# A change to a kernel

A Trainium2 kernel in raw Bass. Each change is traced through the code before it is run; then its result is given, and at the end why.

## The inputs

From the reference program:

~~~python
kernel_name = 'mk_seq_postln_d2_jaxref_r8_1ad02a'
~~~

The reference program's inputs, by name, type and shape:

~~~text
L0_attn_x: float32 [4, 512, 256]
L0_attn_Wq: float32 [256, 256]
L0_attn_Wk: float32 [256, 256]
L0_attn_Wv: float32 [256, 256]
L0_attn_Wo: float32 [256, 256]
L0_attn_Wb: float32 [256, 16]
L0_ffn_amp_w: float32 [256, 256]
L0_ffn_amp_b: float32 [256]
L0_ffn_ph_w: float32 [256, 256]
L0_ffn_ph_b: float32 [256]
L0_ffn_ent_w: float32 [2, 256, 1024]
L0_ffn_ent_b: float32 [2, 1024]
L0_ffn_ent_pw: float32 [2, 1024, 256]
L0_ffn_ent_pb: float32 [2, 256]
L0_ffn_path_w: float32 [2, 2, 256, 256]
L0_ffn_path_b: float32 [2, 2, 256]
L0_ffn_phase: float32 [2, 2, 256]
L0_ffn_ln3_g: float32 [2, 256]
L0_ffn_ln3_b: float32 [2, 256]
L0_ffn_ln4_g: float32 [2, 256]
L0_ffn_ln4_b: float32 [2, 256]
L1_attn_c_attn_w: float32 [288, 256]
L1_attn_c_attn_b: float32 [288]
L1_attn_c_proj_w: float32 [256, 256]
L1_attn_c_proj_b: float32 [256]
L1_ffn_Wg: float32 [256, 8]
L1_ffn_W: float32 [8, 256, 256]
L1_ffn_b: float32 [8, 256]
~~~

## The kernel

This version passes the check below. Parts that the changes do not touch are left out, as marked.

~~~python
import itertools
from contextlib import ExitStack
import numpy as np
import concourse.bass as bass
from concourse import mybir
ALU = mybir.AluOpType
ACT = mybir.ActivationFunctionType
AX = mybir.AxisListType
F32 = mybir.dt.float32
BF16 = mybir.dt.bfloat16
I32 = mybir.dt.int32
P = 128
B, N, D, H = 4, 512, 256, 16
HD = D // H
KD = D // P
R = 32
NT = N // R
G4 = 4
NG = NT // G4
# ... lines 20 to 25 left out
E = 8
# ... lines 27 to 32 left out
    def sem(name):
        held.append(nc.alloc_semaphore(prefix + name))
        return held[-1]
    return sem
def bcast(ap, dims):
    return bass.AP(tensor=ap.tensor, offset=ap.offset, ap=[list(ap.ap[0])] + [list(d) for d in dims])
def rows_bcast(dram, offset, n):
    return bass.AP(tensor=dram.tensor, offset=dram.offset + offset, ap=[[0, P], [1, n]])
def heads_stored(eng, g, i):
    eng.wait_ge(g.q_st[i], 16 * NG // 2)
    eng.wait_ge(g.k_st[i], 16 * 4 * NG // 2)
def phase_qkv(nc, g):
    with ExitStack() as ctx:
        sb = lambda n, s, d=F32: ctx.enter_context(nc.sbuf_tensor(n, s, d))
        sem = semaphores(nc, ctx, "")
        WC = 3 * D + H
        w = sb("l0_wqkvb", [P, KD, WC])
        xT = sb("l0_xT", [P, G4, KD, P])
# ... lines 51 to 57 left out
        ld_x, ld_w, ld_i, ld_c = [sem(f"x_loaded{q}") for q in range(NG)], sem("w_loaded"), sem("identity_loaded"), sem("rope_loaded")
# ... lines 59 to 64 left out
        ps = g.ps
# ... lines 66 to 72 left out
        def _(sp):
            def load_x(q):
                for b in range(B):
                    sp.dma_start(g.X[R * b:R * b + R, G4 * q:G4 * q + G4, :], x_d[b, P * q:P * q + P].rearrange("(c i) d -> i c d", i=R)).then_inc(ld_x[q], 16)
            sp.dma_start(g.idf[:, :], g.ident_d).then_inc(ld_i, 16)
# ... lines 78 to 83 left out
            for q in range(NG):
                if q == LAST:
                    sp.wait_ge(beta_ok, 2 * NG)
# ... lines 87 to 93 left out
        def _(act):
# ... lines 95 to 97 left out
            def transposed(c):
# ... lines 99 to 101 left out
                nc.scalar.copy(xT[:, c % G4, :, :], ps[:, c % 2, 0:KD * P].rearrange("p (k m) -> p k m", k=KD)).then_inc(xT_sb, 1)
            def rows(c):
# ... lines 104 to 106 left out
                nc.scalar.copy(qk[:, c % 8, :], ps[:, 2 + c % 2, :]).then_inc(qk_sb, 1)
            def k_operands(c):
                q, o = c // G4, c % G4 * R
                act.wait_ge(kT_ps, c + 1)
                nc.scalar.copy(g.KT[:, :, c, :], ps[:, 6, :].rearrange("p (g m) -> p g m", g=HG)).then_inc(kk_sb, 1)
                if q >= 2 and c % G4 == 0:
                    act.wait_ge(g.k_st[q % 2], 16 * 4 * (q // 2))
                nc.scalar.copy(QKT[q % 2][:, 4:8, :, o:o + R], ps[:, 6, :].rearrange("p (x b i) -> p x b i", x=4, b=B)).then_inc(kk_sb, 1)
            def exp(q):
                be = g.beta[:, q * G4:(q + 1) * G4, :]
                act.wait_ge(v_sb, (q + 1) * G4)
                nc.scalar.activation(be, be, ACT.Exp, scale=-1.0).then_inc(bexp, 1)
# ... lines 119 to 122 left out
            def k_rows(q):
                act.wait_ge(kn_ok, q + 1)
                nc.scalar.copy(g.VK[:, q * G4:(q + 1) * G4, :, HD:2 * HD], g.KBP[:, q * G4:(q + 1) * G4, :, 0:HD]).then_inc(kr_ok, 1)
# ... lines 126 to 140 left out
            act.wait_ge(kk_sb, 2 * G4 * NG)
# ... lines 142 to 151 left out
        def key_rows(eng, engine, q):
# ... lines 153 to 156 left out
            engine.tensor_tensor(g.KBP[:, gs, :, 0:HD], kv, bcast(ss[:, :, :], [[H, G4], [1, H], [0, HD]]), ALU.mult).then_inc(kn_ok, 1)
            eng.wait_ge(kn_ok, q + 1)
            eng.wait_ge(beta_ok, 2 * q + 2)
            engine.tensor_tensor(g.KBP[:, gs, :, HD:2 * HD], g.KBP[:, gs, :, 0:HD], bcast(g.beta[:, gs, :], [[H, G4], [1, H], [0, HD]]), ALU.mult).then_inc(kb_ok, 1)
        @block.vector
        def _(dve):
# ... lines 163 to 169 left out
            def q_operands(c):
# ... lines 171 to 174 left out
                nc.vector.tensor_copy(QKT[q % 2][:, 0:4, :, o:o + R], ps[:, 7, :].rearrange("p (x b i) -> p x b i", x=4, b=B)).then_inc(qt_sb, 1)
# ... lines 176 to 190 left out
            def beta_steps(q):
                be = g.beta[:, q * G4:(q + 1) * G4, :]
                dve.wait_ge(bexp, q + 1)
                nc.vector.tensor_scalar(be, be, 0.5, 0.5, ALU.mult, ALU.add).then_inc(beta_ok, 1)
                dve.wait_ge(beta_ok, 2 * q + 1)
                nc.vector.reciprocal(be, be).then_inc(beta_ok, 1)
            def keys(q):
# ... lines 198 to 202 left out
                nc.vector.reciprocal(ss[:, :, :], ss[:, :, :]).then_inc(rs_ok, 1)
# ... lines 204 to 289 left out
def phase_delta(nc, g):
    ps = g.ps
    UW = g.KT
    NV, NB2 = 4, 2 * NT
    with ExitStack() as both:
        sb = lambda n, s, d=F32: both.enter_context(nc.sbuf_tensor(n, s, d))
# ... lines 296 to 298 left out
        eye, own = sb("slot_eye_and_minus_one", [P, HD + 1]), sb("own_columns", [P, 2, B * HD])
        delta_blocks(nc, g, ps, UW, VC, IS, eye, own)
        delta_scan(nc, g, ps, UW, VA, VC, IS, eye, own, NV, NB2)
def delta_blocks(nc, g, ps, UW, VC, IS, eye, own):
    with ExitStack() as ctx:
        sb = lambda n, s, d=F32: ctx.enter_context(nc.sbuf_tensor(n, s, d))
        sem = semaphores(nc, ctx, "")
# ... lines 306 to 309 left out
        tmp = sb("update", [P, 64 * H2])
# ... lines 311 to 381 left out
        def _(dve):
# ... lines 383 to 389 left out
            for x in range(2):
                dve.wait_ge(l_ok[x], 16 * 2 * B)
                for j in range(0, CH, 4):
                    lj = L[:, x, j:j + 4, :, j + 1:]
                    nc.vector.tensor_tensor(lj, lj, bcast(bl[:, j:j + 4, H2 * x:H2 * x + H2], [[H, 4], [1, H2], [0, CH - 1 - j]]), ALU.mult).then_inc(la_ok, 1)
# ... lines 395 to 413 left out
        def _(act):
            for u in range(2 * NP):
# ... lines 416 to 418 left out
                for b in range(2, B):
                    diagonal(nc.scalar.copy, u, b).then_inc(at_ok[1], 1)
# ... lines 421 to 423 left out
            for u in range(NP):
                act.wait_ge(uw_ps, u + 1)
                uw_rows(nc.scalar.copy, u).then_inc(uw_ok[1], 1)
# ... lines 427 to 430 left out
            for u in range(NP + 1, 2 * NP, 2):
                act.wait_ge(uw_ps, u + 1)
                uw_rows(nc.scalar.copy, u).then_inc(uw_ok[1], 1)
# ... lines 434 to 436 left out
        def _(pool):
# ... lines 438 to 449 left out
            for f in range(2):
                nc.gpsimd.tensor_copy(IS[:, f, :, :, :].rearrange("p q b e -> p (q b) e"), bcast(eye[:, :], [[0, 2 * B], [1, HD]])).then_inc(start_ok, 1)
# ... lines 452 to 454 left out
        def _(sp):
# ... lines 456 to 473 left out
            sp.dma_start(own[:, :, :].rearrange("p i n -> p (i n)"), g.chain_d[:, HD + 1:]).then_inc(ld, 16)
# ... lines 475 to 480 left out
def delta_scan(nc, g, ps, UW, VA, VC, IS, eye, own, NV, NB2):
    with ExitStack() as ctx:
        sem = semaphores(nc, ctx, "")
# ... lines 484 to 511 left out
        def _(dve):
# ... lines 513 to 518 left out
            for s in range(NB2):
# ... lines 520 to 522 left out
                for f in range(2):
# ... lines 524 to 526 left out
                    nc.vector.tensor_tensor(VA[:, s % NV, f, :, :, :, :].rearrange("p j q b e -> p j q (b e)"), ps[:, 4 * f:4 * f + 4, 0:2 * WB].rearrange("p j (q n) -> p j q n", q=2),
                                            bcast(own[:, s % 2, :], [[0, 4], [0, 2], [1, WB]]), ALU.mult).then_inc(vn_ok[f], 1)
# ... lines 529 to 561 left out
        def _(sp):
            sp.dma_start(g.maskq[:, :], g.maskq_d).then_inc(mask_ld, 16)
            for c in range(NT):
                for b in range(B):
                    sp.wait_ge(vc_ok, B * c + b + 1)
                    sp.dma_start(g.VN[R * (c % 4):R * (c % 4) + R, b, c // 4, :], VC[R * b:R * b + R, c % 2, :, :].rearrange("p h e -> p (h e)")).then_inc(vc_out[c % 2], 16)
# ... lines 568 to 593 left out
def phase_attention(nc, g, name, OT, QT, KT, streamed, max_row, va):
    with ExitStack() as ctx:
        sb = lambda n, s, d=F32: ctx.enter_context(nc.sbuf_tensor(f"{name}_{n}", s, d))
        sem = semaphores(nc, ctx, f"{name}_")
        ps = g.ps
# ... lines 599 to 602 left out
        zero_ok, row_ps, row_ok = sem("max_rows_zeroed"), sem("score_rows_psum"), sem("row_unit_done")
# ... lines 604 to 619 left out
        def _(pe):
            def scoresT(G, u, i, part):
                b, gq, j = G // HG, G % HG, 2 * (u % 2) + i
                n = 2 * UNITS * G + 2 * u + i
                if part == 0:
                    if n >= 3:
                        pe.wait_ge(x_ok, n - 2)
                    if u == 0 and i == 0:
                        pe.wait_ge(row_ok, ROW_AT[G, UNITS] + 1)
# ... lines 629 to 635 left out
            def rows(G, u, i, part):
                b, gq, j = G // HG, G % HG, 2 * (u % 2) + i
                if part == 0 and i == 0:
                    if ROW_AT[G, u] >= 2:
                        pe.wait_ge(row_ok, ROW_AT[G, u] - 1)
# ... lines 641 to 648 left out
            def maxT(G):
                pe.wait_ge(row_ok, max(ROW_AT[G, UNITS] - 1, ROW_AT[G, UNITS - 1] + 1))
# ... lines 651 to 664 left out
            pe.wait_ge(zero_ok, 1)
# ... lines 666 to 682 left out
        def _(dve):
            nc.vector.memset(mx[:, :, :, :], 0.0).then_inc(zero_ok, 1)
            dve.wait_ge(zero_ok, 1)
            for n, (G, u) in enumerate(ROW_ORDER):
                b, gq = G // HG, G % HG
                dve.wait_ge(row_ps, n + 1)
                if u < UNITS:
                    h0 = 2 * (u % 2)
                    for t, o in ROWS[u]:
                        w = (t + 1) * P
                        for i in range(2):
                            out = mx[:, G % 2, t, SLOT * (h0 + i) + max_row:SLOT * (h0 + i) + max_row + 1]
                            last = nc.vector.tensor_tensor_reduce(out=junk[:, ROW_AT[G, u] % 2, i, o:o + w], in0=ps[:, row_bank(G, u, i), o:o + w], in1=g.maskq[:, N - w:N], scale=-1.0,
                                                                  scalar=3.0e38, op0=ALU.add, op1=ALU.min, accum_out=out)
                    last.then_inc(row_ok, 1)
                else:
                    if G >= 2:
                        dve.wait_ge(e_ps, 2 * UNITS * (G - 1))
                    nc.vector.tensor_tensor(QM[:, G % 2, :], QT(b, gq), ps[:, row_bank(G, UNITS, 0), :], ALU.add).then_inc(row_ok, 1)
        @block.scalar
        def _(act):
            def out_group(G):
                b, gq = G // HG, G % HG
                act.wait_ge(pv_ok, G + 1)
                nc.scalar.copy(OT[:, gq, :, R * b:R * b + R], ps[:, PV_BANK, :].rearrange("p (c i) -> p c i", c=NT)).then_inc(ot_sb, 1)
# ... lines 708 to 728 left out
class LayerNorm:
    def __init__(self, nc, ctx, name, eps):
        self.nc = nc
        sb = lambda n, s: ctx.enter_context(nc.sbuf_tensor(f"{name}_{n}", s, F32))
        sem = semaphores(nc, ctx, f"{name}_")
        self.eps = eps
        self.st, self.mv, self.sd, self.rs = sb("stats", [P, 4, 6]), sb("mean_var", [P, 4, 2]), sb("std", [P, 4, 1]), sb("rstd", [P, 4, 1])
        self.nm, self.nm_ok = sb("neg_mean_rstd", [P, 4, 1]), sem("neg_mean_rstd_ok")
        self.st_ok, self.mv_ok, self.sd_ok, self.rs_ok, self.y_ok = sem("stats_ok"), sem("mean_var_ok"), sem("std_ok"), sem("rstd_ok"), sem("normalized")
    def stats(self, dve, n, x):
        nc, s = self.nc, n % 4
        if n >= 4:
            dve.wait_ge(self.y_ok, n - 3)
        nc.vector.bn_stats(self.st[:, s, :], x).then_inc(self.st_ok, 1)
# ... lines 743 to 750 left out
    def rstd(self, dve, n):
        dve.wait_ge(self.sd_ok, n + 1)
        self.nc.vector.reciprocal(self.rs[:, n % 4, :], self.sd[:, n % 4, :]).then_inc(self.rs_ok, 1)
# ... lines 754 to 758 left out
    def apply_act(self, act, n, out, x):
        s = n % 4
        act.wait_ge(self.nm_ok, n + 1)
        self.nc.scalar.activation(out, x, ACT.Identity, scale=self.rs[:, s, :], bias=self.nm[:, s, :]).then_inc(self.y_ok, 1)
# ... lines 763 to 766 left out
def phase_out_proj(nc, g, OT):
    with ExitStack() as ctx:
        sb = lambda n, s, d=F32: ctx.enter_context(nc.sbuf_tensor(f"l1p_{n}", s, d))
        sem = semaphores(nc, ctx, "l1p_")
        ps = g.ps
        W, bias = g.cpT, g.cpb
        rec, on, onT = sb("inv_sum", [P, 2, H]), sb("heads", [P, 2, D]), sb("headsT", [P, 2, KD, P])
        o_ps, rec_ok, on_ok, t_ps, t_sb, y_ps, u_ok, b_ok = (sem("rows_psum"), sem("inv_sum_ok"), sem("heads_ok"), sem("headsT_psum"), sem("headsT_sbuf"),
                                                           sem("proj_psum"), sem("residual_added"), sem("bias_added"))
        zero, zero_ok = sb("zeros", [P, ZW]), sem("zeros_ok")
        gate_ld, x_ps, x_sb = sem("gate_loaded"), sem("xT_psum"), sem("xT_sbuf")
        ln = LayerNorm(nc, ctx, "l1p", g.eps[:, 0:1])
        block = ctx.enter_context(nc.Block())
        LAG = 7
# ... lines 781 to 793 stand in the diff
        def _(pe):
            def rows(c):
                if c >= 2:
                    pe.wait_ge(on_ok, c - 1)
                for q in range(HG):
                    last = nc.tensor.transpose(ps[:, c % 2, q * P:(q + 1) * P], OT[:, q, c, :], g.idf[:, :])
                last.then_inc(o_ps, 1)
            def headsT(c):
# ... lines 802 to 804 left out
                for k in range(KD):
                    last = nc.tensor.transpose(ps[:, 2 + c % 2, k * P:(k + 1) * P], on[:, c % 2, k * P:(k + 1) * P], g.idf[:, :])
                last.then_inc(t_ps, 1)
            def project(c):
                pe.wait_ge(t_sb, c + 1)
                if c >= 2:
                    pe.wait_ge(u_ok, c - 1)
# ... lines 812 to 814 left out
            def xpose(c):
                pe.wait_ge(ln.y_ok, c + 1)
                if c:
                    pe.wait_ge(x_sb, c)
                for k in range(KD):
                    last = nc.tensor.transpose(ps[:, 6, k * P:(k + 1) * P], g.XR[:, c, k * P:(k + 1) * P], g.idf[:, :])
                last.then_inc(x_ps, 1)
            def logits(c):
# ... lines 823 to 825 left out
                for k in range(KD):
                    last = nc.tensor.matmul(ps[:, 7, c * E:(c + 1) * E], g.xTm[:, c, k, :], g.Wg[:, k, :], start=(k == 0), stop=(k == KD - 1))
# ... lines 828 to 843 left out
        def _(dve):
            def heads(c):
# ... lines 846 to 849 left out
                nc.vector.reciprocal(rec[:, c % 2, :], v[:, :, HD]).then_inc(rec_ok, 1)
                dve.wait_ge(rec_ok, c + 1)
                nc.vector.tensor_tensor(on[:, c % 2, :].rearrange("p (h e) -> p h e", h=H), v[:, :, 0:HD],
                                        bcast(rec[:, c % 2, :], [[1, H], [0, HD]]), ALU.mult).then_inc(on_ok, 1)
            def residual(c):
                dve.wait_ge(y_ps, c + 1)
                dve.wait_ge(b_ok, c + 1)
                nc.vector.tensor_tensor(g.X[:, c, :], g.X[:, c, :], ps[:, 4 + c % 2, 0:D], ALU.add).then_inc(u_ok, 1)
            for c in range(NT + 4):
                if c < NT:
                    heads(c)
                if 4 <= c:
                    ln.rstd(dve, c - 4)
                if 2 <= c < NT + 2:
                    residual(c - 2)
                if 4 <= c:
                    ln.shift(dve, c - 4)
                if 2 <= c < NT + 2:
                    dve.wait_ge(u_ok, c - 1)
                    ln.stats(dve, c - 2, g.X[:, c - 2, :])
                    ln.mean_var(dve, c - 2)
        @block.scalar
        def _(act):
            for c in range(NT + LAG):
                if c < NT:
# ... lines 875 to 877 left out
                    nc.scalar.copy(onT[:, c % 2, :, :], ps[:, 2 + c % 2, 0:KD * P].rearrange("p (k m) -> p k m", k=KD)).then_inc(t_sb, 1)
                if 3 <= c < NT + 3:
                    ln.std(act, c - 3)
                if 5 <= c < NT + 5:
                    ln.apply_act(act, c - 5, g.XR[:, c - 5, 0:D], g.X[:, c - 5, :])
                if c >= LAG:
                    act.wait_ge(x_ps, c - LAG + 1)
                    nc.scalar.copy(g.xTm[:, c - LAG, :, :], ps[:, 6, 0:KD * P].rearrange("p (k m) -> p k m", k=KD)).then_inc(x_sb, 1)
        @block.gpsimd
# ... lines 887 to 893 stand in the diff
    for l in range(2):
        for q in range(2):
            sp.dma_start(g.pw[:, l, q, :, :], d["L0_ffn_path_w"][l, q].rearrange("(k p) n -> p k n", p=P)).then_inc(g.path_ld, 16)
    sp.dma_start(g.Wap[:, :, 0:D], d["L0_ffn_amp_w"].rearrange("(k p) n -> p k n", p=P)).then_inc(g.ffn_ld, 16)
    sp.dma_start(g.Wap[:, :, D:], d["L0_ffn_ph_w"].rearrange("(k p) n -> p k n", p=P)).then_inc(g.ffn_ld, 16)
# ... lines 899 to 905 left out
def load_early_ffn_weights(sp, g):
    d = g.d
    for n, w in VECS:
        v = d["L0_ffn_" + n]
        sp.dma_start(g.vec_rows[VEC0[n]:VEC0[n] + w, :], bass.AP(tensor=v.tensor, offset=v.offset, ap=[[P, w], [1, P]])).then_inc(g.early_ld, 16)
# ... lines 911 to 918 left out
def phase_proj_weights(nc, g, OT):
    KF = 4 * D // P
    with ExitStack() as ctx:
        sb = lambda n, s, d=F32: ctx.enter_context(nc.sbuf_tensor(f"l0p_{n}", s, d))
        sem = semaphores(nc, ctx, "l0p_")
        ps = g.ps
        W = sb("wo", [P, KD, D])
        rec, on, onT = sb("inv_sum", [P, 2, H]), sb("heads", [P, 2, D]), sb("headsT", [P, 2, KD, P])
# ... lines 927 to 936 left out
        o_ps, rec_ok, on_ok, t_ps, t_sb, y_ps, u_ok = (sem("rows_psum"), sem("inv_sum_ok"), sem("heads_ok"), sem("headsT_psum"), sem("headsT_sbuf"), sem("proj_psum"), sem("residual_added"))
# ... lines 938 to 940 left out
        ln = LayerNorm(nc, ctx, "l0p", g.eps[:, 0:1])
# ... lines 942 to 957 left out
        def _(pe):
            def rows(c):
                if c >= 2:
                    pe.wait_ge(on_ok, c - 1)
                for q in range(HG):
                    last = nc.tensor.transpose(ps[:, c % 2, q * P:(q + 1) * P], OT[:, q, c, :], g.idf[:, :])
                last.then_inc(o_ps, 1)
            def project(c):
# ... lines 966 to 968 left out
                if c >= 2:
                    pe.wait_ge(u_ok, c - 1)
# ... lines 971 to 973 left out
            def tile(c):
# ... lines 975 to 979 left out
                for k in range(KD):
                    last = nc.tensor.transpose(ps[:, 2 + c % 2, k * P:(k + 1) * P], on[:, c % 2, k * P:(k + 1) * P], g.idf[:, :])
# ... lines 982 to 988 left out
            def columns():
                pe.wait_ge(g.early_ld, 16 * EARLY_LOADS)
                nc.tensor.transpose(bank("cols")[:, 0:NVEC], g.vec_rows[0:NVEC, :], g.idf[0:NVEC, 0:NVEC]).then_inc(w_ps, 1)
# ... lines 992 to 1003 left out
            def ent_product(l, m):
# ... lines 1005 to 1009 left out
                nc.tensor.matmul(o[:, m * P:(m + 1) * P], g.idf[:, :], g.idf[:, :], start=False, stop=True).then_inc(w_ps, 1)
# ... lines 1011 to 1137 left out
        def _(dve):
            def heads(c):
# ... lines 1140 to 1143 left out
                nc.vector.reciprocal(rec[:, c % 2, :], hv[:, :, HD]).then_inc(rec_ok, 1)
                dve.wait_ge(rec_ok, c + 1)
                nc.vector.tensor_tensor(on[:, c % 2, :].rearrange("p (h e) -> p h e", h=H), hv[:, :, 0:HD], bcast(rec[:, c % 2, :], [[1, H], [0, HD]]), ALU.mult).then_inc(on_ok, 1)
            def tile(c):
                if 4 <= c:
                    ln.rstd(dve, c - 4)
                if 2 <= c < NT + 2:
                    dve.wait_ge(y_ps, c - 1)
                    nc.vector.tensor_tensor(g.X[:, c - 2, :], g.X[:, c - 2, :], ps[:, 4 + c % 2, 0:D], ALU.add).then_inc(u_ok, 1)
# ... lines 1153 to 1156 left out
                if 2 <= c < NT + 2:
                    dve.wait_ge(u_ok, c - 1)
# ... lines 1159 to 1167 left out
            def step(ins):
                n[0] += 1
                ins.then_inc(mod_st, 1)
                dve.wait_ge(mod_st, n[0])
# ... lines 1172 to 1192 left out
            def path_weights(l):
                o = ready(f"mod{l}")
                dve.wait_ge(g.path_ld, 16 * 4)
                nc.vector.tensor_tensor(pw[:, l, 0, :, :], pw[:, l, 0, :, :], bcast(o[:, 0:D], [[0, KD], [1, D]]), ALU.mult).then_inc(path_st, 1)
                nc.vector.tensor_tensor(pw[:, l, 1, :, :], pw[:, l, 1, :, :], bcast(o[:, D:], [[0, KD], [1, D]]), ALU.mult).then_inc(free(f"mod{l}"), 1)
# ... lines 1198 to 1201 left out
                for k in range(KD):
                    wd = Wf[:, 2 * l + 1, k, k * P:(k + 1) * P]
                    nc.vector.tensor_tensor(wd, wd, g.idf[:, :], ALU.add).then_inc(path_st, 1)
# ... lines 1205 to 1290 left out
        def _(act):
            def tile(c):
                if c < NT:
# ... lines 1294 to 1296 left out
                    nc.scalar.copy(onT[:, c % 2, :, :], ps[:, 2 + c % 2, 0:KD * P].rearrange("p (k m) -> p k m", k=KD)).then_inc(t_sb, 1)
# ... lines 1298 to 1304 left out
            def ent_wT(l, i):
                s = f"ewT{l}_{i}"
                nc.scalar.copy(ewT[:, l, 2 * i:2 * i + 2, :].rearrange("p k n -> p (k n)"), ready(s)).then_inc(free(s), 1)
            def ent_product(l, m):
                s = f"W{2 * l}_{m}"
                nc.scalar.copy(Wf[:, 2 * l, m, :], ready(s)[:, 0:D]).then_inc(free(s), 1)
            def next_T(s, m):
                n = f"A{s}_{m}"
                nc.scalar.copy(A[s - 1][:, m, 0:D + s - 1], ready(n)[:, 0:D + s - 1]).then_inc(free(n), 1)
            def next_M(s):
                dst = g.M[:, :, (s - 1) * D:s * D] if s < 4 else g.M4[:, :, :]
                nc.scalar.copy(dst, ready(f"M{s}").rearrange("p (k n) -> p k n", k=KD)).then_inc(free(f"M{s}"), 1)
# ... lines 1317 to 1340 left out
            nc.scalar.copy(A[0][:, :, 0:D], ready("A1").rearrange("p (k n) -> p k n", k=KD)).then_inc(free("A1"), 1)
# ... lines 1342 to 1357 left out
            nc.scalar.copy(g.DR[:, :], ready("D4")[:, 0:D]).then_inc(free("D4"), 1)
# ... lines 1359 to 1361 left out
        def _(pool):
# ... lines 1363 to 1365 left out
            nc.gpsimd.tensor_tensor(cen[:, 0, :], cen[:, 0, :], g.idf[:, :], ALU.add).then_inc(const_ok, 1)
# ... lines 1367 to 1384 left out
def phase_ffn(nc, g):
    with ExitStack() as ctx:
        sb = lambda n, s, d=F32: ctx.enter_context(nc.sbuf_tensor(f"ffn_{n}", s, d))
        sem = semaphores(nc, ctx, f"ffn_")
        ps = g.ps
# ... lines 1390 to 1392 left out
        xT = sb("xT", [P, 4, KD, P])
        pih, junk = sb("three_quarters_pi", [P, 1]), sb("squares", [P, 4, D])
        nrm, ie = sb("square_means", [P, NT, 4]), sb("inner_products", [P, NT, 6])
        S, sT = sb("deviations", [P, NT, SLOT]), sb("deviationsT", [P, 2, P])
# ... lines 1397 to 1399 left out
        m_ps, sq_ok, ie_ok, ch_ok, sr_ok = sem("products_psum"), sem("squares_summed"), sem("inner_products_sbuf"), [sem(f"deviation_sums{q}") for q in range(NG)], sem("deviation_roots")
        y_ps, y_sq, s4_ok, r4_ok, hz_ok, xb_ok, fx_ok = (sem("y_psum"), sem("y_squares"), sem("std4_ok"), sem("rstd4_ok"), sem("h_rows"), sem("x_plus_beta"), sem("x_plus_h"))
        ln = LayerNorm(nc, ctx, "ffnln", g.eps[:, 0:1])
# ... lines 1403 to 1411 left out
        def _(pe):
# ... lines 1413 to 1489 left out
            def l1_x(c):
                n = L1T + 5 + c
                pe.wait_ge(t_sb, n - 1)
                pe.wait_ge(ln.y_ok, c + 1)
# ... lines 1494 to 1501 left out
        def _(act):
            def l1_weights(j):
# ... lines 1504 to 1506 left out
                if j == 0:
                    act.wait_ge(h0_ok, NG)
                    act.wait_ge(w_pad, 1)
                if j < 2:
                    nc.scalar.copy(g.wq[:, :, 2 * j:2 * j + 2, :, 0:HD].rearrange("p k x j e -> p k (x j) e"), src.rearrange("p k (h e) -> p k h e", e=HD)).then_inc(t_sb, 1)
                elif j == 2:
                    nc.scalar.copy(g.wq[:, :, HG, :, 0:HD], bass.AP(tensor=src.tensor, offset=src.offset, ap=[list(src.ap[0]), [P, KD], [0, 4], [1, HD]]))
                    nc.scalar.copy(g.wq[:, :, HG, 0:2, V_ROW:V_ROW + HD // 2], src[:, :, HD:2 * HD].rearrange("p k (s e) -> p k s e", s=2)).then_inc(t_sb, 1)
                else:
                    nc.scalar.copy(g.cpT[:, :, (j - 3) * P:(j - 2) * P], src).then_inc(t_sb, 1)
            def l1_x(c):
                n = L1T + 5 + c
                act.wait_ge(t_ps, n + 1)
                nc.scalar.copy(g.xT1[:, :, :, c * R:(c + 1) * R], ps[:, n % 2, 0:KD * P].rearrange("p (k b i) -> p k b i", k=KD, b=B)).then_inc(t_sb, 1)
            def evac(kind, c):
                n = T_AT[kind, c]
                act.wait_ge(t_ps, n + 1)
                if kind == "s":
                    if c >= 2:
                        act.wait_ge(y_ps, 4 * (c - 1))
                    nc.scalar.copy(sT[:, c % 2, :], ps[:, n % 2, 0:P]).then_inc(t_sb, 1)
                else:
# ... lines 1529 to 1531 left out
                    nc.scalar.copy(dst, ps[:, n % 2, 0:KD * P].rearrange("p (k m) -> p k m", k=KD)).then_inc(t_sb, 1)
# ... lines 1533 to 1608 left out
        def _(dve):
# ... lines 1610 to 1635 left out
                def step(ins):
                    n[0] += 1
                    ins.then_inc(ch_ok[q], 1)
                    if n[0] not in (1, 5, 13, 14):
                        dve.wait_ge(ch_ok[q], n[0])
# ... lines 1641 to 1663 left out
            def last_rows(c):
                dve.wait_ge(s4_ok, c + 1)
                nc.vector.reciprocal(rs[:, c:c + 1], sd[:, c:c + 1]).then_inc(r4_ok, 1)
# ... lines 1667 to 1669 left out
                dve.wait_ge(xb_ok, c + 1)
# ... lines 1671 to 1706 left out
        def _(pool):
            for c in range(NT):
                pool.wait_ge(t_ps, T_AT["x", c] + 1)
                nc.gpsimd.tensor_tensor(g.X[:, c, :], g.X[:, c, :], g.gb_last[:, 1, :], ALU.add).then_inc(xb_ok, 1)
            pool.wait_ge(h0_ok, NG)
            nc.gpsimd.memset(g.wq[:, :, :, :, :], 0.0).then_inc(w_pad, 1)
V_ROW = HD + 1
def load_l1_qkv(sp, g):
# ... lines 1715 to 1720 left out
    cb = d["L1_attn_c_attn_b"]
    sp.dma_start(g.qk_bias[:, :], g.slot_one_d).then_inc(g.l1_ld, 16)
    sp.wait_ge(g.l1_ld, 16 * 5)
    for j in range(4):
        for x in range(HG + 1):
            o = HD * (4 * x + j) if x < HG else D
            sp.dma_start(g.qk_bias[SLOT * j:SLOT * j + HD, x:x + 1], bass.AP(tensor=cb.tensor, offset=o, ap=[[1, HD], [1, 1]])).then_inc(g.l1_ld, 16)
    for s in range(2):
        r = SLOT * s + V_ROW
        sp.dma_start(g.qk_bias[r:r + HD // 2, HG:HG + 1], bass.AP(tensor=cb.tensor, offset=D + HD + HD // 2 * s, ap=[[1, HD // 2], [1, 1]])).then_inc(g.l1_ld, 16)
    sp.dma_start(g.cpb[:, :], rows_bcast(d["L1_attn_c_proj_b"], 0, D)).then_inc(g.l1_ld, 16)
L1_LOADS = 5 + 4 * (HG + 1) + 3
def phase_l1_qkv(nc, g):
    with ExitStack() as ctx:
        sem = semaphores(nc, ctx, f"l1q_")
        ps = g.ps
# ... lines 1737 to 1740 left out
        def _(pe):
            def values(b):
# ... lines 1743 to 1745 left out
                for t in range(4):
                    last = nc.tensor.transpose(ps[:, 6 + b % 2, t * P:(t + 1) * P], g.KT1[:, b, t * P:(t + 1) * P], g.idf[:, :])
# ... lines 1748 to 1762 left out
        @block.vector
        def _(dve):
            nc.vector.memset(g.VA1[:, :, HD:2 * HD], 1.0).then_inc(one, 1)
            for b in range(B):
                dve.wait_ge(v_ps, b + 1)
# ... lines 1768 to 1792 stand in the diff
        head_ok = sem("first_tiles_copied")
        or_ok, gt, ex_ok, id_ok, pre_ps, cnt_ps, slot_ok, expert_ok = (sem("order_ok"), sem("gate_steps"), sem("exps_ok"), sem("row_numbers"), sem("before_psum"), sem("count_psum"),
                                                                      sem("slots_ok"), sem("experts_ok"))
        sorted_st, x_ld = sem("rows_sorted"), [sem(f"sorted_loaded{i}") for i in range(len(LOADS))]
        t_ps, t_sb, y_ps, u_ok, row_ok = sem("sortedT_psum"), sem("sortedT_sbuf"), sem("expert_psum"), sem("residual_added"), sem("row_int_ok")
        out_st = g.out_stored
        ln = LayerNorm(nc, ctx, "moeln", g.eps[:, 0:1])
# ... lines 1800 to 1802 left out
        def _(sp):
            sp.wait_ge(sorted_st, 16 * NT)
            for i, (t0, n) in enumerate(LOADS):
                if i % 2 == 0:
                    sp.dma_start(xs[:, t0:t0 + n, :], g.sorted_d[t0 * P:(t0 + n) * P].rearrange("(t p) n -> p t n", p=P)).then_inc(x_ld[i], 16)
            for i in range(4):
                sp.wait_ge(out_st[i], 16 * ((NTS + 3 - i) // 4))
# ... lines 1810 to 1823 stand in the diff
                    pe.wait_ge(slot_ok, 1)
                if t >= 2:
                    pe.wait_ge(t_sb, t - 1)
                for k in range(KD):
                    last = nc.tensor.transpose(ps[:, 2 + t % 2, k * P:(k + 1) * P], xs[:, t, k * P:(k + 1) * P], g.idf[:, :])
                last.then_inc(t_ps, 1)
            def product(t):
# ... lines 1831 to 1840 stand in the diff
                if t + 1 < NTS:
                    sortedT(t + 1)
                product(t)
        @block.scalar
# ... lines 1845 to 1850 stand in the diff
                    act.dma_start(xs[:, t0:t0 + n, :], g.sorted_d[t0 * P:(t0 + n) * P].rearrange("(t p) n -> p t n", p=P)).then_inc(x_ld[i], 16)
            for t in range(NTS + 4):
                if t < NTS:
                    act.wait_ge(t_ps, t + 1)
                    if t >= 2:
                        act.wait_ge(y_ps, t - 1)
                    nc.scalar.copy(xT[:, t % 2, :, :], ps[:, 2 + t % 2, 0:KD * P].rearrange("p (k m) -> p k m", k=KD)).then_inc(t_sb, 1)
                if 2 <= t < NTS + 2:
                    ln.std(act, t - 2)
                if 4 <= t:
# ... lines 1861 to 1879 stand in the diff
                pool.wait_ge(ln.y_ok, t + 1)
                pool.wait_ge(row_ok, t + 1)
                nc.gpsimd.indirect_dma_start(out=g.out.rearrange("b n d -> (b n) d"), out_offset=bass.IndirectOffsetOnAxis(ap=row[:, t:t + 1], axis=0), in_=yo[:, t % 4, :], in_offset=None,
                                             bounds_check=B * N - 1, oob_is_err=False).then_inc(out_st[t % 4], 16)
        @block.vector
        def _(dve):
            per_tile = lambda t: bcast(t[:, :], [[1, NT], [0, E]])
            n = [0]
            def step(ins):
                n[0] += 1
                ins.then_inc(gt, 1)
                dve.wait_ge(gt, n[0])
            dve.wait_ge(g.logits_ps, 1)
            step(nc.vector.tensor_copy(lg[:, :, :], ps[:, 7, 0:NT * E].rearrange("p (c e) -> p c e", c=NT)))
            step(nc.vector.tensor_reduce(mxl[:, :], lg[:, :, :], AX.X, ALU.max))
            step(nc.vector.tensor_tensor(lg[:, :, :], lg[:, :, :], per_tile(mxl), ALU.subtract))
            dve.wait_ge(or_ok, E)
            step(nc.vector.scalar_tensor_tensor(out=oh[:, :, :], in0=lg[:, :, :], scalar=0.0, in1=bcast(order[:, :], [[0, NT], [1, E]]), op0=ALU.is_equal, op1=ALU.mult))
            step(nc.vector.tensor_reduce(first[:, :], oh[:, :, :], AX.X, ALU.max))
            step(nc.vector.tensor_tensor(oh[:, :, :], oh[:, :, :], per_tile(first), ALU.is_equal))
            was = oh
            for i in range(4):
                z, now = 1 << i, run[:, (i + 1) % 2, :, :]
                nc.vector.tensor_copy(now[:, 0:z, :], was[:, 0:z, :]).then_inc(head_ok, 1)
                step(nc.vector.tensor_tensor(now[:, z:, :], was[:, z:, :], was[:, 0:NT - z, :], ALU.add))
                dve.wait_ge(head_ok, i + 1)
# ... lines 1906 to 1912 stand in the diff
            step(nc.vector.tensor_reduce(tl[:, :], cm[:, :, :], AX.X, ALU.add))
            step(nc.vector.tensor_tensor(tm[:, :, :], bcast(tl[:, :], [[0, E], [1, E]]), below.rearrange("p (e x) -> p e x", e=E), ALU.mult))
            step(nc.vector.tensor_reduce(st[:, :], tm[:, :, :], AX.X, ALU.add))
            dve.wait_ge(pre_ps, 1)
            step(nc.vector.scalar_tensor_tensor(out=pf[:, :, :], in0=bcast(st[:, :], [[0, NT], [1, E]]), scalar=float(P), in1=ps[:, 0, 0:NT * E].rearrange("p (c e) -> p c e", c=NT),
                                                op0=ALU.mult, op1=ALU.add))
# ... lines 1919 to 1941 stand in the diff
                    ln.mean_var(dve, t)
def program(nc, g, upto=99):
    with ExitStack() as ctx:
        sb = lambda n, s, d=F32: ctx.enter_context(nc.sbuf_tensor(n, s, d))
        g.ps = ctx.enter_context(nc.psum_tensor("psum", [P, 8, 512], F32))
        g.out_stored = [ctx.enter_context(nc.semaphore(f"output_stored{i}")) for i in range(4)]
        g.X = sb("x_rows", [P, NT, D])
        g.idf = sb("identity", [P, P])
# ... lines 1950 to 1973 left out
        late = [0, KD * B * N]
# ... lines 1975 to 1999 left out
        g.We, g.Wg = sb("expert_w", [P, KD, E, D]), sb("gate_w", [P, KD, E])
        g.route_ld, g.zero_st = ctx.enter_context(nc.semaphore("routing_consts_loaded")), ctx.enter_context(nc.semaphore("sorted_zeroed"))
        g.we_ld, g.logits_ps = ctx.enter_context(nc.semaphore("expert_weights_loaded")), ctx.enter_context(nc.semaphore("logits_psum"))
        g.xTm = g.rows32k[:, 0:NT * KD * P].rearrange("p (c k m) -> p c k m", c=NT, k=KD)
        with ExitStack() as c2:
            sb2 = lambda n, s, d=F32: c2.enter_context(nc.sbuf_tensor(n, s, d))
            OT = sb2("l1_heads_out", [P, HG, NT, P])
            with ExitStack() as c3:
                g.QT1 = c3.enter_context(nc.sbuf_tensor("l1_q_heads", [P, HG, B, N], F32, side="right"))
                g.KT1 = c3.enter_context(nc.sbuf_tensor("l1_k_heads", [P, B, N], F32, side="right"))
                phase_l1_qkv(nc, g)
                phase_attention(nc, g, "l1", OT, lambda b, gq: g.QT1[:, gq, b, :], lambda b, gq: g.KT1[:, b, :], False, HD, lambda b, kb, h: g.VA1[:, 4 * b + kb, :])
            g.XR, g.route, g.be = (ctx.enter_context(nc.sbuf_tensor(n, s, F32, side="right")) for n, s in (("rows_and_choice", [P, NT, XW]), ("routing_consts", [P, ROUTE[-1]]), ("expert_b", [E, D])))
# ... lines 2013 to 2016 left out
def consts():
    low = np.float32(-3e38)
    q, k = np.arange(P)[:, None], np.arange(P)[None, :]
    slot = np.arange(P)[:, None] % SLOT
    col, own = np.arange(HD)[None, :], np.arange(2 * B * HD)[None, :]
    inv = (1.0 / (np.float32(10000.0) ** (np.arange(0, HD, 2, dtype=np.float32) / np.float32(HD)))).astype(np.float32)
    th = (np.arange(N, dtype=np.float32)[:, None] * inv).astype(np.float32)
    cos, sin = np.cos(th), np.sin(th)
    lay = lambda a: np.ascontiguousarray(np.tile(a.reshape(NT, R, HD).transpose(1, 0, 2), (B, 1, 1)), dtype=np.float32)
    return {
        "ident": np.eye(P, dtype=np.float32),
        "maskq": np.concatenate([np.zeros((P, N - P), np.float32), np.where(k > q, low, np.float32(0))], 1),
# ... lines 2029 to 2035 stand in the diff
    }
_INS = ["L0_attn_x", "L0_attn_Wq", "L0_attn_Wk", "L0_attn_Wv", "L0_attn_Wo", "L0_attn_Wb", "L0_ffn_amp_w", "L0_ffn_amp_b",
        "L0_ffn_ph_w", "L0_ffn_ph_b", "L0_ffn_ent_w", "L0_ffn_ent_b", "L0_ffn_ent_pw", "L0_ffn_ent_pb", "L0_ffn_path_w",
        "L0_ffn_path_b", "L0_ffn_phase", "L0_ffn_ln3_g", "L0_ffn_ln3_b", "L0_ffn_ln4_g", "L0_ffn_ln4_b",
        "L1_attn_c_attn_w", "L1_attn_c_attn_b", "L1_attn_c_proj_w", "L1_attn_c_proj_b", "L1_ffn_Wg", "L1_ffn_W", "L1_ffn_b"]
def build(nc, arrays, upto=99):
# ... lines 2042 to 2046 left out
    g.out = nc.dram_tensor("out_0_dram", (B, N, D), F32, kind="ExternalOutput").ap()
    scratch = lambda n, s, t: nc.dram_tensor(n, s, t, kind="Internal").ap()
    g.heads_d = scratch("heads_scratch", (2, P, HG * B * N), F32)
    g.gram_d, g.inv_d = scratch("gram_scratch", (2, P, 2, NT * P), F32), scratch("inverse_scratch", (2, P, CH * P), F32)
    g.beta_d = scratch("beta_scratch", (P, NT * H), F32)
    g.sorted_d = scratch("sorted_scratch", (NTS * P, XW), F32)
    program(nc, g, upto)
def kernel(**inputs):
# ... lines 2055 to 2057 left out
    arrays = {n: np.ascontiguousarray(inputs[n]) for n in _INS}
# ... lines 2059 to 2062 left out
~~~

## The check

Each version is built for the chip and then run in the instruction-level simulator with its race detector on. The run must end, and the outputs must be finite and agree with the reference within bounds. A version can fail by a data race, a semaphore race, a deadlock, NaN or inf, wrong values, a read of memory that it has not written, or a refusal by the build. The simulator fills memory that was never written with NaN and refuses most reads of bytes that still belong to an earlier tile.

## Change 1, to the kernel above

~~~diff
--- before.py
+++ after.py
@@ -781,13 +781,13 @@
         @block.sync
         def _(sp):
             sp.dma_start(g.Wg[:, :, :], g.d["L1_ffn_Wg"].rearrange("(k p) n -> p k n", p=P)).then_inc(gate_ld, 16)
+            sp.wait_ge(zero_ok, 1)
+            for i in range(NZERO):
+                sp.dma_start(bass.AP(tensor=g.sorted_d.tensor, offset=g.sorted_d.offset + i * P * ZW, ap=[[ZW, P], [1, ZW]]), zero[:, :]).then_inc(g.zero_st, 16)
             sp.dma_start(g.route[:, :], g.route_d).then_inc(g.route_ld, 16)
             sp.dma_start(g.be[:, :], g.d["L1_ffn_b"]).then_inc(g.we_ld, 16)
             for e in range(E):
                 sp.dma_start(g.We[:, :, e, :], g.d["L1_ffn_W"][e].rearrange("(k p) n -> p k n", p=P)).then_inc(g.we_ld, 16)
-            sp.wait_ge(zero_ok, 1)
-            for i in range(NZERO):
-                sp.dma_start(bass.AP(tensor=g.sorted_d.tensor, offset=g.sorted_d.offset + i * P * ZW, ap=[[ZW, P], [1, ZW]]), zero[:, :]).then_inc(g.zero_st, 16)
             sp.wait_ge(gate_ld, 16)
             sp.wait_ge(g.zero_st, 16 * NZERO)
         @block.tensor
@@ -887,7 +887,7 @@
         def _(pool):
             for c in range(NT):
                 nc.gpsimd.tensor_tensor(g.X[:, c, :], g.X[:, c, :], bias[:, :], ALU.add).then_inc(b_ok, 1)
-                if c == 3:
+                if c == 0:
                     nc.gpsimd.memset(zero[:, :], 0.0).then_inc(zero_ok, 1)
 def load_ffn_weights(sp, g):
     d = g.d
@@ -1768,25 +1768,26 @@
                 src = ps[:, 6 + b % 2, :].rearrange("p (t s e) -> p t s e", t=4, s=4)[:, :, 0:2, V_ROW:V_ROW + HD // 2]
                 nc.vector.tensor_copy(g.VA1[:, 4 * b:4 * b + 4, 0:HD].rearrange("p t (s e) -> p t s e", s=2), src).then_inc(v_ok, 1)
 NTS = NT + E - 1
-XW = D + 2
+XW = 2 * D + 2
 LOADS = [(t, 1) for t in range(4)] + [(t, 2) for t in range(4, 12, 2)] + [(12, 4), (16, 4), (20, 3)]
-NZERO = 6
-ZW = NTS * XW // NZERO
-ROUTE = list(itertools.accumulate((0, NT, E * E, NTS, NT, P, 1)))
+NZERO, ZW = NTS, XW
+ROUTE = list(itertools.accumulate((0, NT, E * E, NTS, NT, P)))
 def phase_moe(nc, g):
     with ExitStack() as ctx:
         sb = lambda n, s, d=F32: ctx.enter_context(nc.sbuf_tensor(f"moe_{n}", s, d))
         sem = semaphores(nc, ctx, f"moe_")
         ps = g.ps
         We, be, XR, rt = g.We, g.be, g.XR, g.route
-        lim, below, tile_no, row_no, before, expert_no = (rt[:, ROUTE[i]:ROUTE[i + 1]] for i in range(6))
+        lim, below, tile_no, row_no, before = (rt[:, ROUTE[i]:ROUTE[i + 1]] for i in range(5))
         lg, pr, oh = sb("logits", [P, NT, E]), sb("exps", [P, NT, E]), sb("choice", [P, NT, E])
         mxl, sm, first = sb("max", [P, NT]), sb("sum", [P, NT]), sb("first_rank", [P, NT])
         run = sb("choices_so_far", [P, 2, NT, E])
         cm, tl, tm, st, en = (sb("over_limit", [P, E, NT]), sb("tiles", [P, E]), sb("tiles_below", [P, E, E]), sb("first_tile", [P, E]), sb("end_tile", [P, E]))
         pf, pos, slot = sb("slots", [P, NT, E]), sb("slot", [P, NT]), sb("slot_int", [P, NT], I32)
         te, expert = sb("tiles_past", [P, NTS, E]), sb("tile_expert", [P, NTS], I32)
-        ef, own = sb("tile_expert_f", [P, NTS]), sb("own_expert", [E, NTS])
+        ef = sb("tile_expert_f", [P, NTS])
+        cb, cT = sb("combine", [P, NT, E]), sb("combineT", [E, NT, P])
+        ct_ps, ct_sb, b_ps, xb_ok = sem("combineT_psum"), sem("combineT_sbuf"), sem("bias_psum"), sem("bias_added")
         order, ones = sb("order", [P, E]), sb("ones", [P, P])
         xs, row = sb("sorted_rows", [P, NTS, XW]), sb("row_int", [P, NTS], I32)
         xT, yo = sb("sorted_T", [P, 2, KD, P]), sb("out_rows", [P, 4, D])
@@ -1810,14 +1811,26 @@
         @block.tensor
         def _(pe):
             pe.wait_ge(gt, 6)
+            pe.wait_ge(g.route_ld, 16)
             nc.tensor.matmul(ps[:, 0, 0:NT * E], before, oh[:, :, :].rearrange("p c e -> p (c e)"), start=True, stop=False)
             pe.wait_ge(gt, 10)
             pe.wait_ge(head_ok, 4)
             pe.wait_ge(or_ok, E + 1)
             nc.tensor.matmul(ps[:, 1, 0:E], ones[:, :], run[:, 0, NT - 1, :], start=True, stop=True).then_inc(cnt_ps, 1)
             nc.tensor.matmul(ps[:, 0, E:NT * E], ones[:, :], run[:, 0, 0:NT - 1, :].rearrange("p c e -> p (c e)"), start=False, stop=True).then_inc(pre_ps, 1)
-            pe.wait_ge(expert_ok, 2)
+            pe.wait_ge(gt, 13)
             pe.wait_ge(g.we_ld, 16 * (1 + E))
+            for q in range(NG):
+                for j in range(G4):
+                    last = nc.tensor.transpose(ps[0:E, 2 + q, j * P:(j + 1) * P], cb[:, q * G4 + j, :], g.idf[:, :])
+                last.then_inc(ct_ps, 1)
+            for c in range(NT):
+                if c % G4 == 0:
+                    pe.wait_ge(ct_sb, c // G4 + 1)
+                if c >= 2:
+                    pe.wait_ge(xb_ok, c - 1)
+                nc.tensor.matmul(ps[:, 6 + c % 2, 0:D], cT[:, c, :], be[:, :], start=True, stop=True).then_inc(b_ps, 1)
+            pe.wait_ge(expert_ok, 1)
             def sortedT(t):
                 pe.wait_ge(x_ld[load_of[t]], 16)
                 if t == 0:
@@ -1831,10 +1844,9 @@
                 e = pe.value_load(expert[0:1, t:t + 1], min_val=0, max_val=E - 1)
                 if t >= 2:
                     pe.wait_ge(u_ok, t - 1)
-                nc.tensor.matmul(ps[:, 4 + t % 2, 0:D], bcast(own[:, t:t + 1], [[0, P]]), be[:, :], start=True, stop=False)
                 pe.wait_ge(t_sb, t + 1)
                 for k in range(KD):
-                    last = nc.tensor.matmul(ps[:, 4 + t % 2, 0:D], xT[:, t % 2, k, :], We[:, k, bass.ds(e, 1), :].rearrange("p e n -> p (e n)"), start=False, stop=(k == KD - 1))
+                    last = nc.tensor.matmul(ps[:, 4 + t % 2, 0:D], xT[:, t % 2, k, :], We[:, k, bass.ds(e, 1), :].rearrange("p e n -> p (e n)"), start=(k == 0), stop=(k == KD - 1))
                 last.then_inc(y_ps, 1)
             sortedT(0)
             for t in range(NTS):
@@ -1845,6 +1857,9 @@
         def _(act):
             act.wait_ge(gt, 3)
             nc.scalar.activation(pr[:, :, :], lg[:, :, :], ACT.Exp).then_inc(ex_ok, 1)
+            for q in range(NG):
+                act.wait_ge(ct_ps, q + 1)
+                nc.scalar.copy(cT[:, q * G4:(q + 1) * G4, :], ps[0:E, 2 + q, :].rearrange("p (c m) -> p c m", c=G4)).then_inc(ct_sb, 1)
             act.wait_ge(sorted_st, 16 * NT)
             for i, (t0, n) in enumerate(LOADS):
                 if i % 2:
@@ -1861,19 +1876,20 @@
                     s = t - 4
                     if s >= 4:
                         act.wait_ge(out_st[s % 4], 16 * (s // 4))
-                    ln.apply_act(act, s, yo[:, s % 4, :], xs[:, s, 0:D])
+                    ln.apply_act(act, s, yo[:, s % 4, :], xs[:, s, D:2 * D])
         @block.gpsimd
         def _(pool):
             for e in range(E):
                 nc.gpsimd.memset(order[:, e:e + 1], float(E - e)).then_inc(or_ok, 1)
             nc.gpsimd.memset(ones[:, :], 1.0).then_inc(or_ok, 1)
             pool.wait_ge(g.route_ld, 16)
-            nc.gpsimd.tensor_copy(XR[:, :, D + 1], row_no).then_inc(id_ok, 1)
+            nc.gpsimd.tensor_copy(XR[:, :, 2 * D + 1], row_no).then_inc(id_ok, 1)
             pool.wait_ge(g.zero_st, 16 * NZERO)
             pool.wait_ge(gt, 12)
             pool.wait_ge(id_ok, 1)
             pool.wait_ge(slot_ok, 1)
             for c in range(NT):
+                pool.wait_ge(xb_ok, c + 1)
                 nc.gpsimd.indirect_dma_start(out=g.sorted_d, out_offset=bass.IndirectOffsetOnAxis(ap=slot[:, c:c + 1], axis=0), in_=XR[:, c, :], in_offset=None,
                                              bounds_check=NTS * P - 1, oob_is_err=False).then_inc(sorted_st, 16)
             for t in range(NTS):
@@ -1906,7 +1922,8 @@
                 was = now
             dve.wait_ge(ex_ok, 1)
             step(nc.vector.tensor_reduce(sm[:, :], pr[:, :, :], AX.X, ALU.add))
-            step(nc.vector.reciprocal(XR[:, :, D], sm[:, :]))
+            step(nc.vector.reciprocal(XR[:, :, 2 * D], sm[:, :]))
+            step(nc.vector.tensor_tensor(cb[:, :, :], oh[:, :, :], bcast(XR[:, 0, 2 * D:2 * D + 1], [[XW, NT], [0, E]]), ALU.mult))
             dve.wait_ge(cnt_ps, 1)
             dve.wait_ge(g.route_ld, 16)
             step(nc.vector.tensor_tensor(cm[:, :, :], bcast(ps[:, 1, 0:E], [[1, E], [0, NT]]), bcast(lim, [[0, E], [1, NT]]), ALU.is_gt))
@@ -1919,23 +1936,25 @@
             step(nc.vector.tensor_tensor(pf[:, :, :], pf[:, :, :], oh[:, :, :], ALU.mult))
             step(nc.vector.tensor_reduce(pos[:, :], pf[:, :, :], AX.X, ALU.add))
             nc.vector.tensor_copy(slot[:, :], pos[:, :]).then_inc(slot_ok, 1)
+            for c in range(NT):
+                dve.wait_ge(b_ps, c + 1)
+                nc.vector.tensor_tensor(XR[:, c, D:2 * D], XR[:, c, 0:D], ps[:, 6 + c % 2, 0:D], ALU.add).then_inc(xb_ok, 1)
             step(nc.vector.tensor_tensor(en[:, :], st[:, :], tl[:, :], ALU.add))
             step(nc.vector.tensor_tensor(te[:, :, :], bcast(tile_no, [[1, NTS], [0, E]]), bcast(en[:, :], [[0, NTS], [1, E]]), ALU.is_ge))
             step(nc.vector.tensor_reduce(ef[:, :], te[:, :, :], AX.X, ALU.add))
             step(nc.vector.tensor_scalar(ef[:, :], ef[:, :], float(E - 1), None, ALU.min))
             nc.vector.tensor_copy(expert[:, :], ef[:, :]).then_inc(expert_ok, 1)
-            nc.vector.tensor_scalar(own[:, :], ef[0:E, :], expert_no[0:E, :], None, ALU.is_equal).then_inc(expert_ok, 1)
             for t in range(NTS + 3):
                 if t < NTS:
                     dve.wait_ge(x_ld[load_of[t]], 16)
-                    nc.vector.tensor_scalar(row[:, t:t + 1], xs[:, t, D + 1:D + 2], -1.0, float(2 * B * N), ALU.mult, ALU.add).then_inc(row_ok, 1)
+                    nc.vector.tensor_scalar(row[:, t:t + 1], xs[:, t, 2 * D + 1:2 * D + 2], -1.0, float(2 * B * N), ALU.mult, ALU.add).then_inc(row_ok, 1)
                     dve.wait_ge(y_ps, t + 1)
-                    nc.vector.scalar_tensor_tensor(out=xs[:, t, 0:D], in0=ps[:, 4 + t % 2, 0:D], scalar=xs[:, t, D:D + 1], in1=xs[:, t, 0:D], op0=ALU.mult, op1=ALU.add).then_inc(u_ok, 1)
+                    nc.vector.scalar_tensor_tensor(out=xs[:, t, D:2 * D], in0=ps[:, 4 + t % 2, 0:D], scalar=xs[:, t, 2 * D:2 * D + 1], in1=xs[:, t, D:2 * D], op0=ALU.mult, op1=ALU.add).then_inc(u_ok, 1)
                 if 3 <= t:
                     ln.rstd(dve, t - 3)
                 if t < NTS:
                     dve.wait_ge(u_ok, t + 1)
-                    ln.stats(dve, t, xs[:, t, 0:D])
+                    ln.stats(dve, t, xs[:, t, D:2 * D])
                 if 3 <= t:
                     ln.shift(dve, t - 3)
                 if t < NTS:
@@ -2029,7 +2048,7 @@
         "chain": np.concatenate([np.where(slot == col, 1, 0), np.where(slot >= HD, -1, 0),
                                  np.where((q // R == own // HD % B) & (q % R // CH == own // (B * HD)), 1, 0)], 1).astype(np.float32),
         "route": np.concatenate([np.tile(P * np.arange(NT), (P, 1)), np.tile(np.tril(np.ones((E, E)), -1).reshape(1, -1), (P, 1)), np.tile(np.arange(NTS), (P, 1)),
-                                 2 * B * N - (N * (q // R) + R * np.arange(NT)[None, :] + q % R), q < k, q], 1).astype(np.float32),
+                                 2 * B * N - (N * (q // R) + R * np.arange(NT)[None, :] + q % R), q < k], 1).astype(np.float32),
         "ones": np.ones((1, N), np.float32),
         "slot_one": np.tile((np.arange(P)[:, None] % SLOT == HD) & (np.arange(HG + 1)[None, :] == HG), 1).astype(np.float32),
         "cos": lay(np.concatenate([cos, cos], 1)), "sin": lay(np.concatenate([-sin, sin], 1)),
~~~

### Trace

1. The hunks in order.
 - Out-projection SP: the zeroing of `g.sorted_d` moves ahead of the `route`, `be` and `We` loads; `zero_ok`, `zero_st`.
 - Out-projection Pool: the memset of `zero` moves from c == 3 to c == 0.
 - Constants: XW 258 to 514, NZERO 6 to 23, ZW = 514; ROUTE loses its last column. `own` goes; `cb`, `cT`, `ct_ps`, `ct_sb`, `b_ps`, `xb_ok` arrive.
 - PE: a `route_ld` wait, 16 transposes into banks 2 to 5, 16 bias matmuls into banks 6 and 7, `expert_ok` 2 to 1, per-tile bias matmul removed with `start=(k == 0)`.
 - ACT: four copies into `cT`; the normalisation source becomes xs[D:2D].
 - Pool: the row-number column is 2D+1; `xb_ok` wait before each scatter.
 - DVE: the reciprocal goes to column 2D, step `cb` is added, then a bias loop and new columns in the tile loop.
 - `route` loses `q`.

2. Does the zeroing cover the buffer? `sorted_d` is (NTS*P, XW), with NTS = 16+8-1 = 23, so 23·128·514 elements. DMA i starts at i·128·514 and writes 128 rows of 514. i = 0, 11 and 22 meet end to end, and the last ends at the buffer's end. `zero` is [P, ZW] = [128, 514], the same shape. SP still waits `g.zero_st` for 16·23 before its body ends, so `zero` outlives its readers; Pool waits the same figure before scattering. Covered.

3. Can moving the wait stall SP? `zero_ok` comes from Pool's second instruction, whose memset waits for nothing from SP beyond what b_ok's first add needs. The lines above that add in Pool's body are printed, and no wait stands among them. The later `route`, `be` and `We` DMAs still increment `route_ld` to 16 and `we_ld` to 16·9. No cycle.

4. ROUTE: accumulate(0,16,64,23,16,128) gives 0,16,80,103,119,247. Five slices use indices 0 to 5. The constant concatenates 16+64+23+16+128 = 247 columns. `expert_no` was read only for `own`, which is removed with it. Widths agree.

5. gt counts. Copy, max, subtract are 1 to 3; choice, first, equality 4 to 6; the four prefix rounds 7 to 10; sum 11; reciprocal 12; `cb` 13. `step` waits on each count, so `cb` reads a completed reciprocal: the Trainium skill's Vector page says the DRAIN alone would not protect that read. Pool's `gt, 12` still means the reciprocal; PE's `gt, 13` means `cb`. In `bcast(XR[:, 0, 2 * D:2 * D + 1], [[XW, NT], [0, E]])` the start is column 512 and the step is 514 over 16 rows, inside the 8224-element partition row.

6. Could Pool's `XR[:, :, 2 * D + 1]` write clash with it? Column 513 against 512: disjoint bytes. Scatter c waits `gt` 12, `id_ok`, `slot_ok` and `xb_ok` c+1, covering columns 512, 513, the indices and 256 to 511. Columns 0 to 255 were written by `apply_act` in the previous phase. Every byte has a writer.

7. PE transposes: q = 0 writes bank 2, q = 3 bank 5, each with four [128,8] to [8,128] results at columns 0, 128, 256, 384. Do repeated bit clears in one bank hurt? Nothing accumulates there, and the PSUM page of the Trainium skill allows four such transposes in a bank. `last` carries `ct_ps`; ACT waits q+1 and copies the whole bank to `cT`. At q = 1 PE writes bank 3 while ACT reads bank 2: different banks.

8. Bias matmuls: c = 0 waits `ct_sb` 1 and writes bank 6; c = 1 bank 7; c = 2 waits `xb_ok` 1, so DVE has finished reading bank 6; c = 15 waits `xb_ok` 14 and `ct_sb` 4. Is bank 7 still holding logits? DVE read them at step 1, long before `gt` 13. Operands are cT[:, c, :] [8,128] and be [8,256], contraction 8, output [128,256], in one bank. `be` is covered by `we_ld` 144. Ordered.

9. Deadlock over the new chain? DVE at step 13 depends on `ex_ok` only. It then waits `cnt_ps` and `pre_ps`, which PE issues before its `gt, 13` wait. PE transposes, ACT copies, and the bias matmuls 0 and 1 need nothing from the DVE loop; DVE c = 0 raises `xb_ok` to 1, freeing matmul 2. PE's c = 15 needs 14, raised after b_ps 14. DVE then computes `expert`; PE waits `expert_ok` 1, its sole remaining increment. ACT waits `sorted_st` only after its four copies, and Pool's scatters need just `xb_ok`. The chain ends.

10. Banks afterwards: sortedT uses 2 and 3, product 4 and 5. PE's c = 12 wait on `ct_sb` 4 precedes both, so ACT's reads of 2 to 5 are finished. Product now opens each group with k == 0, so the first matmul overwrites and the second adds; the two tiles sit in different banks, and t waits `u_ok` t-1 before reuse.

11. Operands: the DVE bias add takes one SBUF and one PSUM input, fp32; legal. ACT reads PSUM and writes SBUF. Pool touches SBUF only. Scatter rows are 514 wide on both sides.

12. Values. The old result was gate·(xW+b)+x. The new columns D:2D hold x + Σ choice·gate·b, then ps·gate is added: the same sum. `stats` and `apply_act` both read D:2D, and PE transposes 0:D, which no longer gets overwritten. Is a padding slot safe? Zeros give row 2·B·N = 4096, above the bound 2047, so nothing is stored, and its normalisation is of zeros with eps. The row column moved consistently to 2D+1 in writer and reader.

13. Space: xs grows from 23,736 to 47,288 bytes, XR from 16,512 to 32,896, cT adds 8,192, cb 512. XR with route and be is 32,896+988+1,024 = 34,908 on the right side, against 40,960 for QT1 and KT1 earlier there. The remaining allocations are left out, so the total cannot be formed; this is the remaining risk.

14. Weighing: no access was left unordered. The riskiest new access is the reuse of banks 6 and 7 by the bias matmuls, closed by `pe.wait_ge(xb_ok, c - 1)`; the scatter's new columns are closed by `pool.wait_ge(xb_ok, c + 1)`. The forecast is a pass, with the unseen SBUF total as the main doubt.

Verdict before the run: it passes the check (chance of passing: 82 in 100).

### Result

The version passed the check. It also gave the right result on a Trainium2 chip.

## Why change 1 passed

A near version failed with a data race:

~~~text
RaceCondition: Single-core race (core 0)
READ(routing_consts) without proper synchronization with prior op WRITE(routing_consts) that updates routing_consts_loaded to 16, but this READ only waited on routing_consts_loaded >= 0 since its last clear or decrement (230 increments before that are not counted). The prior op is SDMA packets on HWDGE queue of SP (qSPDynamicHW) engines 0,1,2,3,4,5,6,7,8,9,10,11,12,13,14,15 (#248 on engine 0).
[cut]
~~~

From that version to this one:

~~~diff
--- before.py
+++ after.py
@@ -1812,4 +1812,5 @@
         def _(pe):
             pe.wait_ge(gt, 6)
+            pe.wait_ge(g.route_ld, 16)
             nc.tensor.matmul(ps[:, 0, 0:NT * E], before, oh[:, :, :].rearrange("p c e -> p (c e)"), start=True, stop=False)
             pe.wait_ge(gt, 10)
~~~

The place most easily broken is PE's first matmul, which reads `before`, a slice of `g.route`. In the old order SP issued the `route` DMA, then the zeroing DMAs, and ended on `sp.wait_ge(g.zero_st, 16 * NZERO)`. The DMA page of the Trainium skill says a semaphore increment lands only after every earlier write from that SDMA engine. Both transfers span 128 partitions, hence 16 engines, so the full `zero_st` count likely also proved `route` landed.

Change 1 issues the zeroing first. `zero_st` then says nothing about the later `route` DMA, and `pe.wait_ge(gt, 6)` carries no `route_ld` wait: DVE reaches its own only after step 13. The added `pe.wait_ge(g.route_ld, 16)` closes this.

The near version differs by exactly that line. Its message names a READ of `routing_consts` that waited on `routing_consts_loaded >= 0` against a WRITE on SP's queue raising it to 16. It names no reading engine; the one-line difference points to PE's matmul. The deciding rule, that a reader must be ordered after the DMA's full count, or after the full count of a later DMA on the same queue and the same engines, comes from the message and the skill page.

The trace in hindsight. The forecast was right, but no step closed the deciding risk. Step 1 lists "a `route_ld` wait", and step 3 tests the moved DMAs only for a stall, not for who relied on their order; step 14 names banks 6 and 7 as riskiest.
Step 2 is wrong in its words "i = 0, 11 and 22 meet end to end": those three do not adjoin; each DMA i ends where DMA i + 1 starts, so its conclusion holds.
Step 8 is false: "c = 15 waits `xb_ok` 14 and `ct_sb` 4"; `ct_sb` 4 is waited at c = 12, since 15 % 4 is 3.
Step 9 is false: "Pool's scatters need just `xb_ok`"; they also follow `zero_st`, `gt` 12, `id_ok` and `slot_ok`.
Step 9 is false too: "DVE at step 13 depends on `ex_ok` only"; it also follows `logits_ps`, `or_ok` and `head_ok`.
Step 13 rests on left-out lines (`HG`, other allocations); the pass settles its space doubt.

To carry over. When DMAs on one queue are reordered, check every reader of a transfer that now comes after the one whose semaphore is waited on; each such reader needs a wait that covers its own load.
